# A change to a kernel

A Trainium2 kernel in raw Bass. Each change is traced through the code before it is run; then its result is given, and at the end why.

## The inputs

From the reference program:

~~~python
kernel_name = 'mk_cond_seq_d4_seqx_r4_2608f1'
~~~

The reference program's inputs, by name, type and shape:

~~~text
x: float32 [32, 64, 256]
cond_1024: float32 [32, 256]
mask_BxS_bf0: bool [32, 64]
L0_cond_w_adaln1: float32 [512, 256]
L0_cond_b_adaln1: float32 [512]
L0_cond_w_adaln2: float32 [512, 256]
L0_cond_b_adaln2: float32 [512]
L0_cond_wq: float32 [256, 256]
L0_cond_bq: float32 [256]
L0_cond_wk: float32 [256, 256]
L0_cond_bk: float32 [256]
L0_cond_wv: float32 [256, 256]
L0_cond_bv: float32 [256]
L0_cond_wo: float32 [256, 256]
L0_cond_bo: float32 [256]
L0_cond_w1: float32 [1024, 256]
L0_cond_b1: float32 [1024]
L0_cond_w2: float32 [256, 1024]
L0_cond_b2: float32 [256]
L1_cond_norm1_w: float32 [256]
L1_cond_norm1_b: float32 [256]
L1_cond_norm2_w: float32 [256]
L1_cond_norm2_b: float32 [256]
L1_cond_adaln1_W: float32 [256, 768]
L1_cond_adaln1_b: float32 [768]
L1_cond_adaln2_W: float32 [256, 768]
L1_cond_adaln2_b: float32 [768]
L1_cond_in_proj_W: float32 [256, 1024]
L1_cond_conv_w: float32 [512, 1, 4]
L1_cond_conv_b: float32 [512]
L1_cond_x_proj_W: float32 [512, 80]
L1_cond_dt_proj_W: float32 [16, 512]
L1_cond_dt_proj_b: float32 [512]
L1_cond_A_log: float32 [512, 32]
L1_cond_Dp: float32 [512]
L1_cond_out_proj_W: float32 [512, 256]
L1_cond_w1: float32 [256, 384]
L1_cond_w2: float32 [256, 384]
L1_cond_w3: float32 [384, 256]
L2_cond_Wqkv: float32 [256, 768]
L2_cond_Wproj: float32 [256, 256]
L2_cond_bproj: float32 [256]
L2_cond_W1: float32 [256, 1024]
L2_cond_b1: float32 [1024]
L2_cond_W2: float32 [1024, 256]
L2_cond_b2: float32 [256]
L2_cond_g1: float32 [256]
L2_cond_be1: float32 [256]
L2_cond_g2: float32 [256]
L2_cond_be2: float32 [256]
L2_cond_Wada: float32 [256, 1536]
L2_cond_bada: float32 [1536]
L3_cond_adaln_mamba_w: float32 [256, 768]
L3_cond_adaln_mamba_b: float32 [768]
L3_cond_adaln_mlp_w: float32 [256, 768]
L3_cond_adaln_mlp_b: float32 [768]
L3_cond_mlp_w1: float32 [256, 512]
L3_cond_mlp_w2: float32 [256, 512]
L3_cond_mlp_w3: float32 [512, 256]
L3_cond_fwd_in_w: float32 [256, 1024]
L3_cond_fwd_xproj_w: float32 [512, 640]
L3_cond_fwd_dt_bias: float32 [512]
L3_cond_fwd_A_log: float32 [512, 64]
L3_cond_fwd_D: float32 [512]
L3_cond_fwd_out_w: float32 [512, 256]
L3_cond_bwd_in_w: float32 [256, 1024]
L3_cond_bwd_xproj_w: float32 [512, 640]
L3_cond_bwd_dt_bias: float32 [512]
L3_cond_bwd_A_log: float32 [512, 64]
L3_cond_bwd_D: float32 [512]
L3_cond_bwd_out_w: float32 [512, 256]
~~~

## The kernel

This version passes the check below. Parts that the changes do not touch are left out, as marked.

~~~python
import itertools
from contextlib import ExitStack
import numpy as np
import concourse.bass as bass
from concourse import mybir
P = 128
D = 256
KC = D // P
BATCH, SEQ = 32, 64
TOKENS = BATCH * SEQ
T = 512
NBLK = TOKENS // T
BB = T // SEQ
# ... lines 14 to 19 left out
DC = DI // P
SCALED = 3
EPS = 1e-5
VECTORS = [
# ... lines 24 to 26 left out
    ("L1_cond_adaln1_b", 6), ("L1_cond_adaln2_b", 6), ("L1_cond_conv_b", 4),
# ... lines 28 to 37 left out
VCONV = _at
NVEC = _at + 16
SITES = [
    dict(w="L0_cond_w_adaln1", at=0, b="L0_cond_b_adaln1", scale=0, shift=2, gate=None, norm=None, silu=False),
    dict(w="L0_cond_w_adaln2", at=0, b="L0_cond_b_adaln2", scale=0, shift=2, gate=None, norm=None, silu=False),
    dict(w="L1_cond_adaln1_W", at=0, b="L1_cond_adaln1_b", scale=2, shift=0, gate=4,
         norm=("L1_cond_norm1_w", "L1_cond_norm1_b"), silu=True),
    dict(w="L1_cond_adaln2_W", at=0, b="L1_cond_adaln2_b", scale=2, shift=0, gate=4,
         norm=("L1_cond_norm2_w", "L1_cond_norm2_b"), silu=True),
    dict(w="L2_cond_Wada", at=0, b="L2_cond_bada", scale=2, shift=0, gate=4,
         norm=("L2_cond_g1", "L2_cond_be1"), silu=True),
    dict(w="L2_cond_Wada", at=6, b="L2_cond_bada", scale=8, shift=6, gate=10,
         norm=("L2_cond_g2", "L2_cond_be2"), silu=True),
    dict(w="L3_cond_adaln_mamba_w", at=0, b="L3_cond_adaln_mamba_b", scale=2, shift=0, gate=4, norm=None, silu=False),
    dict(w="L3_cond_adaln_mlp_w", at=0, b="L3_cond_adaln_mlp_b", scale=2, shift=0, gate=4, norm=None, silu=False),
]
SCALE, SHIFT, GATE = range(3)
ATTN = {
    0: dict(bq="L0_cond_bq", bk="L0_cond_bk", bv="L0_cond_bv", bo="L0_cond_bo",
            b1="L0_cond_b1", b2="L0_cond_b2", gated=False),
    2: dict(bq=None, bk=None, bv=None, bo="L2_cond_bproj", b1="L2_cond_b1", b2="L2_cond_b2", gated=True),
}
DIRS = ("fwd_", "bwd_")
RUNS = 2 * NBLK
# ... lines 62 to 71 left out
def pipe_jobs3(r):
# ... lines 73 to 95 left out
    if head:
        jobs += [(f"dt{j}", DC, 3) for j in range(DC)] + [("bc", DC, 3 if closes(r) else 15)]
# ... lines 98 to 102 left out
def pipe_jobs1(r):
    head, tail = r < RUNS - 1, r >= 2 and r % 2 == 0
    first, gated = r % 2 == 1 and head, r >= 3 and r % 2 == 1 or r == RUNS
# ... lines 106 to 109 left out
    if norms:
        jobs += [("mean", KC, 3 if gated or tail and head else 10)]
    if head and r % 2 == 0:
        jobs += [("bc", DC, 3)]
    if r == RUNS:
        jobs += [("var", KC, 10)]
    if gated:
        jobs += [(f"gate{j}", KC, 3) for j in range(HIDDEN1)]
    if r < RUNS and norms:
        jobs += [("var", KC, 3 if tail or gated and not first else 16)]
    if gated and not first:
        jobs += [(f"up{j}", KC, 3) for j in range(HIDDEN1)]
    if first:
        jobs += [(f"in{j}", KC, 7) for j in range(DC - 1)] + [("in3", KC, 14 if gated else 12), ("bc", DC, 3)]
        jobs += [(f"up{j}", KC, 3) for j in range(HIDDEN1)] if gated else []
    if head:
        jobs += [(f"dt{j}", 1, 4) for j in range(DC)]
    if gated:
# ... lines 128 to 145 left out
    def read(self, name, later):
        return self.piece(name, self.at[name][1] - 1) + later
# ... lines 148 to 156 left out
                step = s * DC + (10 if s % (states * together) == 0 else 9) + j
                self.adds.setdefault(step, []).append((s, j))
PIPES = {1: Pipe(32, 2, pipe_jobs1, 1, lambda r: 2 if r % 2 else 12 if r >= 2 else 28),
         3: Pipe(64, 1, pipe_jobs3, 2, lambda r: 2 if r >= 3 and r % 2 else 13 if r >= 1 else 3)}
SKIPS = (17, 19, 21, 23)
def pipe_steps1():
    pe, act, dve, pool = [], [], [], []
    for r in range(-1, RUNS + 1):
        head, tail = r < RUNS - 1, r >= 2 and r % 2 == 0
        first, gated = r % 2 == 1 and head, r >= 3 and r % 2 == 1 or r == RUNS
        norms = tail or r % 2 == 1 and r > 0
        pe += [f"{job[0]}@{r}" for job in pipe_jobs1(r)]
        a, v, g = [], [], []
        if 0 <= r < RUNS:
            g += ["skip0", "skip1"]
        if tail:
            a += ["yt"]
            v += ["yt"] + [f"ytb{j}" for j in range(DC)] + ["out0", "x0", "out1", "x1"]
        if head and r % 2 == 0:
            a += ["silu_x"]
        if norms:
            a += ["square"]
            v += ["mean", "normed"]
            g += ["scaled", "h"]
        if head and r % 2 == 0:
            a += ["bc"]
        if r == RUNS:
            a += ["var", "rstd"]
        ups = [f"up{j}" for j in range(HIDDEN1)] if gated else []
        if gated:
            a += [f"gate{j}" for j in range(HIDDEN1)] + ([] if first else ["silu_g"])
        if not first:
            v += ups
# ... lines 190 to 197 stand in the diff
            g += ["soft0", "product0", "soft1", "product1"]
        if gated:
            v += ["down0", "end0", "down1", "end1"]
        if 0 <= r and r % 2 == 0 and head:
            a += ["silu_z"]
            v += [f"z{j}" for j in range(DC)]
        if head:
            a += ["bt", "dtx0", "dtx1"]
            v += ["dtx2", "dtx3"]
        for to, names in ((act, a), (dve, v), (pool, g)):
            to += [f"{n}@{r}" for n in names]
    return pe, act, dve, pool
def pipe_steps3():
    pe, act, dve, pool = [], [], [], []
    for r in range(-1, RUNS + 1):
        run, head = 0 <= r < RUNS, r < RUNS - 1
        pe += [f"{job[0]}@{r}" for job in pipe_jobs3(r)]
        a, v, g = [], [], []
        if run:
            g += ["skip0", "skip1"]
        if r >= 1:
            a += ["yt"]
            v += ["yt"] + (["down1", "end1"] if r >= 3 and r % 2 else [])
            v += [f"ytb{j}" for j in range(DC)] + ["out0", "x0", "out1", "x1"]
        if run:
            v += ["z0", "z1"]
        if normalises(r):
            a += ["square", "var", "rstd"]
            v += ["mean"]
            g += ["added", "squares", "scaled", "h"]
        if run:
            v += ["z2", "z3"]
# ... lines 230 to 237 left out
        if closes(r):
            a += [f"gate{j}" for j in range(DC)] + ["silu_g"]
            v += [f"up{j}" for j in range(DC)]
        a += (["silu_x"] if head else []) + (["silu_z"] if run else [])
        if head:
            a += [f"abs{j}" for j in range(DC)] + ["exp", "ln", "bc", "bt", "dtx0", "dtx1"]
# ... lines 244 to 263 left out
def attention_steps(gated):
    pe, act, dve, pool = [], [], [], []
    for i in range(0 if gated else -1, NBLK + 1):
# ... lines 267 to 269 left out
        def sums(name):
            return [n for c in range(KC) for n in ([f"{name}{c}_gated"] if gated else []) + [f"{name}{c}"]]
# ... lines 272 to 324 left out
def build(nc, a, out, c_rows):
# ... lines 326 to 329 left out
    with ctx:
# ... lines 331 to 335 left out
        MOD = sb("modulation", [P, len(SITES), 3, KC, BATCH])
        VEC = sb("vectors", [P, NVEC])
# ... lines 338 to 351 left out
        WORK = sb("work", [P, 21504])
        PS = ctx.enter_context(nc.psum_tensor("psum", [P, 8, T], f32))
# ... lines 354 to 367 left out
        S = region(WORK, 14336, PAIRS, HEADS, SEQ)
# ... lines 369 to 379 left out
        Z1, XS1, XC1 = (region(WORK, o, DC, T) for o in (1024, 3072, 5120))
# ... lines 381 to 386 left out
        AHEAD = {
            1: dict(dt=(region(WORK, 7168, DC, T), region(WA, 4096, DC, T)),
# ... lines 389 to 394 left out
                    c=region(WA, 0, 2, 2, T), xs=XS1, soft=lambda r: SOFT1)}
# ... lines 396 to 420 left out
        W1 = dict(inp=region(WC, 0, KC, 2 * DI), bc=region(WC, 2048, DC, 80), dt=region(WC, 2368, DI),
                  out=region(WC, 2880, DC, D))
        WM1 = dict(w1=region(WC, 3904, KC, 384), w2=region(WC, 4672, KC, 384), w3=region(WC, 5440, HIDDEN1, D))
        W3 = dict(x=region(WC, 0, KC, DI), dt=region(WC, 1024, DC, DI), bc=region(WC, 3072, DC, P),
# ... lines 425 to 432 left out
        def vec(name, c):
            return ZERO[:, 0:1] if name is None else VEC[:, VCOL[name] + c:VCOL[name] + c + 1]
# ... lines 435 to 445 left out
        steps = {l: {e: Steps(sem(f"{e}_steps{l}"), n)
                     for e, n in zip(("pe", "act", "dve", "pool"), attention_steps(ATTN[l]["gated"]))} for l in ATTN}
# ... lines 448 to 453 left out
        scan_sems = {l: {n: sem(f"{n}{l}") for n in (
# ... lines 455 to 460 left out
            "skip_added",
# ... lines 462 to 465 left out
        def _(sp):
# ... lines 467 to 474 left out
            load(VEC[:, :], a["vectors"], dma_cond)
# ... lines 476 to 500 left out
            load(W1["bc"], xp, dma_w[1])
# ... lines 502 to 505 left out
            def c_row(l, r, rows):
                sp.wait_ge(pipe[l]["act"].semaphore, pipe[l]["act"].lead(f"bc@{r - 1}"))
# ... lines 508 to 533 left out
            def x_weights(r, s):
                load(W3["x"], inproj(r)[:, :, 0:DI], s)
                load(W3["dt"], xproj(r)[:, :, 0:DI], s)
                load(W3["bc"], xproj(r)[:, :, DI:DI + P], s)
# ... lines 538 to 553 left out
            after("pe", "bc@-1")
            x_weights(1, dma_wx)
            for p in range(RUNS * PIPES[3].states // 2):
# ... lines 557 to 561 left out
                if i == 30 and r + 2 < RUNS:
                    after("pe", f"bc@{r}")
# ... lines 564 to 575 left out
        def _(pe):
            def pipeline(l):
                pl, st, ss, buf = PIPES[l], pipe[l], scan_sems[l], AHEAD[l]
                mine = st["pe"]
                pe.wait_ge(dma_w[l], 16 * NW[l])
                def made(engine, name):
                    pe.wait_ge(st[engine].semaphore, st[engine].lead(name))
                reader = {}
                def claim(bank, *readers):
                    for engine, name in reader.get(bank, ()):
# ... lines 586 to 619 left out
                def tail(r, product, turn, by, yt, w, loaded=None):
# ... lines 621 to 623 left out
                    def gated(k):
# ... lines 625 to 630 left out
                    for c in range(KC):
                        yield from product(f"out{c}", [by("dve", f"x{c}")], chunk(w, c),
                                           [YG[:, k, :] for k in range(DC)], gated)
# ... lines 634 to 644 left out
                def beside1(r):
                    product, turn, by = jobs_of(r)
                    head, ends = r < RUNS - 1, r >= 2 and r % 2 == 0
                    norm1, gated = r % 2 == 1 and head, r >= 3 and r % 2 == 1 or r == RUNS
                    norms = ends or r % 2 == 1 and r > 0
                    nb = (r + 1) // 2 % NBLK if r % 2 else r // 2 - 1
                    xs = [XS1[:, k, :] for k in range(DC)]
                    h = [H[:, k, :] for k in range(KC)]
                    h2 = [H1B[:, k, :] for k in range(KC)]
                    def low_rank():
                        yield from product("bc", [by("act", "bc")], [W1["bc"][:, k, :] for k in range(DC)], xs,
                                           first(lambda: made("act", f"silu_x@{r}")), 80)
# ... lines 657 to 662 left out
                    if r < RUNS:
                        if gated:
# ... lines 665 to 677 left out
                    if gated and not norm1:
                        yield from up()
                    if norm1:
                        for j in range(DC):
                            yield from product(f"in{j}", [by("dve", f"conv{j}_7")], chunk(W1["inp"], j), h,
                                               first(lambda: h_made(r)))
                        yield from low_rank()
                        if gated:
                            yield from up()
                    if head:
                        for j in range(DC):
                            yield from product(f"dt{j}", [by("dve", f"dt{j}")], [W1["dt"][0:32, j * P:(j + 1) * P]],
                                               [XDBL[0:32, :]], first(lambda: made("act", f"bc@{r}")))
                    if gated:
# ... lines 692 to 698 left out
                    if head:
                        yield from turn("bt", [by("act", "bt")], lambda: made("act", f"bc@{r}"),
                                        [XDBL[0:80, t * P:(t + 1) * P] for t in range(TT)], 80, 80)
                        yield from scaled_inputs(r, turn, by)
                def beside3(r):
# ... lines 704 to 734 left out
                    if normalises(r):
                        yield from average("mean", "mean", "added")
# ... lines 737 to 752 left out
                    if head:
                        for j in range(DC):
                            yield from product(f"dt{j}", [by("dve", f"dt{j}")], chunk(W3["dt"], j), xs,
                                               first(lambda: made("act", f"silu_x@{r}")))
                        yield from product("bc", [by("act", "bc")], [W3["bc"][:, k, :] for k in range(DC)], xs)
# ... lines 758 to 761 left out
                    if head:
                        yield from turn("bt", [by("act", "bt")], lambda: made("act", f"bc@{r}"),
# ... lines 764 to 766 left out
                def scan_input(q):
# ... lines 768 to 770 left out
                    if j == 0:
                        if n == 0:
                            made("dve", f"dtx3@{r - 1}")
                        pe.wait_ge(ss["scaled_ready"], s + 1)
                    if q >= LOOKAHEAD:
                        pe.wait_ge(ss["state_ready"], q - LOOKAHEAD + 1)
# ... lines 777 to 781 left out
                    last.then_inc(ss["input_ready"], 1)
                def add_up(s, j):
# ... lines 784 to 788 left out
                    if j == 0:
                        pe.wait_ge(ss["prod_ready"], s + 1)
# ... lines 791 to 796 left out
                    if j == DC - 1:
                        last.then_inc(ss["sum_done"], 1)
                def add_skip(r, j):
# ... lines 800 to 804 left out
                    if j == DC - 1:
                        last.then_inc(ss["skip_added"], 1)
# ... lines 807 to 809 left out
                for q in range(-LOOKAHEAD, max(pl.adds) + 1):
                    if q + LOOKAHEAD < pl.scans:
                        scan_input(q + LOOKAHEAD)
                    for s, j in pl.adds.get(q, ()):
# ... lines 814 to 826 left out
            def attention(l, following, preceding=None):
                st = steps[l]
                mine = st["pe"]
                def made(engine, name):
                    pe.wait_ge(st[engine].semaphore, st[engine].lead(name))
                reader = {}
                def claim(bank, *readers):
                    for semaphore, count in reader.get(bank, ()):
                        pe.wait_ge(semaphore, count)
                    reader[bank] = readers
                def site_sums(s, bank):
# ... lines 838 to 840 left out
                    for kind, first in enumerate((site["scale"], site["shift"], site["gate"])):
# ... lines 842 to 853 left out
                for i in range(-1 if l == 0 else 0, NBLK + 1):
# ... lines 855 to 857 left out
                    def ahead(second, last):
                        name = second if l == 0 else last
                        while i == NBLK and name and pipe[l + 1]["pe"].next < pipe[l + 1]["pe"].place[f"{name}@-1"]:
                            next(following)
# ... lines 862 to 872 left out
                    def average(name, bank, reads, added):
                        product(name, bank, reads, [MEAN[:, :]], [added[:, 0, :]])
# ... lines 875 to 959 left out
                    ahead("in1", "in1")
# ... lines 961 to 975 left out
                    ahead("in3", "in3")
# ... lines 977 to 996 left out
                    ahead(None, "bc")
# ... lines 998 to 1010 left out
                    ahead(None, "dtx3")
# ... lines 1012 to 1018 left out
                    ahead("bt", None)
# ... lines 1020 to 1046 left out
            for _ in last:
                pass
        @block.scalar
        def _(act):
# ... lines 1051 to 1056 left out
            f(CSILU[:, :, :], COND[:, :, :], ACT.Silu).then_inc(cond_silu_ready, 1)
            act.wait_ge(const_ready, 1)
            def pipeline(l):
                pl, st, ss, buf = PIPES[l], pipe[l], scan_sems[l], AHEAD[l]
                mine = st["act"]
                def made(engine, name):
                    act.wait_ge(st[engine].semaphore, st[engine].lead(name))
# ... lines 1064 to 1067 left out
                def copy_sums(r, yt, done):
                    yield 9
                    made("pe", f"dtx3@{r - 2}")
                    act.wait_ge(ss["sum_done"], r * pl.states)
# ... lines 1072 to 1077 left out
                    f(SQ, XC, ACT.Square).then_inc(done("square"), 1)
                def deviation(r, plan, rstd, done):
                    yield plan.read("var", 2)
                    made("pe", f"var@{r}")
                    f(rstd, rstd, ACT.Ln, bias=EPSC[:, 0:1]).then_inc(done("var"), 1)
                    made("act", f"var@{r}")
                    f(rstd, rstd, ACT.Exp, scale=-0.5).then_inc(done("rstd"), 1)
                def gate(r, tensor, at, last, name, done, copied="act"):
                    yield at
                    made(copied, f"{last}@{r}")
                    tables(SILU)
                    f(tensor, tensor, ACT.Silu).then_inc(done(name), 1)
                    tables(EXP_LN)
                def magnitude(r, plan, bank, bias, j, done, free=None):
                    yield plan.read(f"dt{j}", 2)
                    made("pe", f"dt{j}@{r}")
                    if free:
                        made("dve", free)
                    f(buf["soft"](r)[:, j, :], bank[f"dt{j}"], ACT.Abs, bias=bias).then_inc(done(f"abs{j}"), 1)
                def scaled_inputs(r, plan, bank, done):
                    for t in (0, 1):
                        yield plan.read(f"dtx{t}", 2)
                        made("pe", f"dtx{t}@{r}")
                        f(buf["dtx"][(r + 1) % 2][:, t, :], bank[f"dtx{t}"], ACT.Copy).then_inc(done(f"dtx{t}"), 1)
                def beside1(r):
                    plan, bank, done = jobs_of(r)
                    head, ends = r < RUNS - 1, r >= 2 and r % 2 == 0
                    norm1, gated = r % 2 == 1 and head, r >= 3 and r % 2 == 1 or r == RUNS
                    norms = ends or r % 2 == 1 and r > 0
                    def silu_x(at, source, ready):
                        yield at
                        ready()
                        tables(SILU)
# ... lines 1111 to 1119 stand in the diff
                        made("pe", f"bc@{r}")
                        if r >= 0:
# ... lines 1122 to 1128 stand in the diff
                        yield from copy_sums(r, YT1(r), done)
                    if head and r % 2 == 0:
                        yield from silu_x(25, XC1, added)
                    if norms:
                        yield from square(r, plan, done)
                    if head and r % 2 == 0:
                        yield from low_rank()
                    if r == RUNS:
                        yield from deviation(r, plan, bank["var"], done)
                    if gated:
                        for j in range(HIDDEN1):
                            yield plan.read(f"gate{j}", 2)
                            made("pe", f"gate{j}@{r}")
                            f(SG1(r)[:, j, :], bank[f"gate{j}"], ACT.Copy).then_inc(done(f"gate{j}"), 1)
                        if not norm1:
                            yield from gate(r, SG1(r), plan.read("gate2", 4), "gate2", "silu_g", done)
# ... lines 1145 to 1150 stand in the diff
                        for i in range(2):
                            two = slice(2 * i, 2 * i + 2)
                            for j in (2 * i, 2 * i + 1):
                                yield from magnitude(r, plan, bank, vec("L1_cond_dt_proj_b", j), j, done,
                                                     f"up2@{r}" if gated and j == 0 else None)
                            yield plan.read(f"dt{2 * i + 1}", 4)
                            made("act", f"abs{2 * i + 1}@{r}")
                            f(SOFT1[:, two, :], SOFT1[:, two, :], ACT.Exp, scale=-1.0).then_inc(done(f"exp{i}"), 1)
                            yield plan.read(f"dt{2 * i + 1}", 5)
                            made("act", f"exp{i}@{r}")
                            f(SOFT1[:, two, :], SOFT1[:, two, :], ACT.Ln, bias=ONEC[:, 0:1]).then_inc(done(f"ln{i}"), 1)
                    if 0 <= r and r % 2 == 0 and head:
                        yield from gate(r, Z1, plan.read("z3", 5), "z3", "silu_z", done, "dve")
                    if head:
                        yield plan.read("bt", 2)
                        made("pe", f"bt@{r}")
                        f(buf["b"][(r + 1) % 2], bank["bt"][:, 0:TT * 80].rearrange(
                            "p (t n) -> p t n", t=TT)[:, :, 16:48], ACT.Copy).then_inc(done("bt"), 1)
                        yield from scaled_inputs(r, plan, bank, done)
                def beside3(r):
                    plan, bank, done = jobs_of(r)
                    run, head = 0 <= r < RUNS, r < RUNS - 1
                    def copy(name, dst):
                        yield plan.read(name, 2)
                        made("pe", f"{name}@{r}")
                        f(dst, bank[name], ACT.Copy).then_inc(done(name), 1)
                    if r >= 1:
                        yield from copy_sums(r, YT3, done)
                    if normalises(r):
                        yield from square(r, plan, done)
                        yield from deviation(r, plan, bank["var"], done)
                    if closes(r):
                        for j in range(DC):
# ... lines 1184 to 1188 left out
                    if closes(r):
                        made("act", f"gate3@{r}")
                        f(SG3, SG3, ACT.Silu).then_inc(done("silu_g"), 1)
                    if head:
                        made("dve", f"in3@{r}")
                        f(XS3, XS3, ACT.Silu).then_inc(done("silu_x"), 1)
                    if run:
                        made("dve", f"z3@{r}")
                        f(Z3, Z3, ACT.Silu).then_inc(done("silu_z"), 1)
                    tables(EXP_LN)
                    if head:
                        pre = DIRS[(r + 1) % 2]
                        for j in range(DC):
                            yield from magnitude(r, plan, bank, vec(f"L3_cond_{pre}dt_bias", j), j, done,
# ... lines 1203 to 1205 left out
                        f(buf["soft"](r), buf["soft"](r), ACT.Exp, scale=-1.0).then_inc(done("exp"), 1)
                        yield plan.read("dt3", 6)
                        made("act", f"exp@{r}")
                        f(buf["soft"](r), buf["soft"](r), ACT.Ln, bias=ONEC[:, 0:1]).then_inc(done("ln"), 1)
                        yield plan.read("bc", 2)
                        made("pe", f"bc@{r}")
                        if r >= 0:
                            act.wait_ge(crow_out[3], 16 * (r + 1))
                        f(BCROW, bank["bc"], ACT.Copy).then_inc(done("bc"), 1)
# ... lines 1215 to 1220 left out
                def decay_of(q):
# ... lines 1222 to 1226 left out
                    if q >= DECAYS:
                        act.wait_ge(ss["state_ready"], q - DECAYS + 1)
# ... lines 1229 to 1231 left out
                    f(seqs[:, :, lo:lo + SEQ - 1], dts[:, :, lo:lo + SEQ - 1], ACT.Exp,
                      scale=rate).then_inc(ss["decay_ready"], 1)
                def scale_input(s, t):
                    r, n = divmod(s, pl.states)
                    if t == 0 and s >= INPUTS:
                        act.wait_ge(ss["input_ready"], (s - INPUTS + 1) * DC)
# ... lines 1238 to 1242 left out
                    weight = buf["b"][r % 2][:, t, n:n + 1]
                    if t < SCALED:
                        f(buf["scaled"][s % INPUTS][t], buf["dtx"][r % 2][:, t, :], ACT.Copy, scale=weight)
                    else:
                        f(buf["diagonal"][s % INPUTS], IDENT[:, :], ACT.Copy,
                          scale=weight).then_inc(ss["scaled_ready"], 1)
# ... lines 1249 to 1266 left out
            def attention(l, following, preceding=None):
# ... lines 1268 to 1270 left out
                for i in range(-1 if l == 0 else 0, NBLK + 1):
                    now, mlp, nxt = 0 <= i < NBLK, i >= 1, i < NBLK
                    def made(engine, name):
                        act.wait_ge(st[engine].semaphore, st[engine].lead(f"{name}@{i}"))
                    def done(name):
                        return mine.sem(f"{name}@{i}")
                    def ahead(second, last):
                        name = second if l == 0 else last
                        while i == NBLK and name and pipe[l + 1]["act"].next < pipe[l + 1]["act"].place[f"{name}@-1"]:
                            next(following)
# ... lines 1281 to 1283 left out
                    def project(name, dst, bank):
                        for c in range(KC):
                            made("pe", f"{name}{c}")
                            f(dst[:, c, :], PS[:, bank + c, :], ACT.Identity,
                              bias=vec(cfg["b" + name], c)).then_inc(done(f"{name}{c}"), 1)
# ... lines 1289 to 1291 left out
                    def rsqrt(name, bank, rstd):
                        made("pe", f"{name}_var")
                        f(rstd, PS[:, bank, :], ACT.Ln, bias=EPSC[:, 0:1]).then_inc(done(f"{name}_var"), 1)
                        made("act", f"{name}_var")
                        f(rstd, rstd, ACT.Exp, scale=-0.5).then_inc(done(f"{name}_rstd"), 1)
                    def values(half, bank):
                        made("pe", f"v{half}")
                        for r in range(2):
                            last = f(VBD[64 * r:64 * r + 64, half * 4:half * 4 + 4, :, r, :],
                                     PS[64 * r:64 * r + 64, bank, :].rearrange(
                                         "p (b h d) -> p b h d", b=4, h=HEADS // 2), ACT.Copy)
                        last.then_inc(done(f"v{half}"), 1)
                    def exps(p):
                        made("dve", f"sub{p}")
                        f(S[:, p, :, :], S[:, p, :, :], ACT.Exp).then_inc(done(f"exp{p}"), 1)
                    def turned(p):
                        made("pe", f"tr{p}")
                        f(PT[:, p % 2, :, :], PS[:, 2:4, :].rearrange("p a (h n) -> p (a h) n", n=P),
                          ACT.Copy).then_inc(done(f"pt{p}"), 1)
                    def outputs(p):
                        made("pe", f"av{p}")
                        for c in range(KC):
                            last = f(AO[:, c, p * P:(p + 1) * P], PS[:, 4, c * P:(c + 1) * P],
                                     ACT.Identity, bias=vec(cfg["bv"], c))
                        last.then_inc(done(f"o{p}"), 1)
                    def gelus(*chunks):
                        tables(GELU)
                        for j in chunks:
                            made("pe", f"up{j}")
                            f(G[l][:, j, :], PS[:, (6, 7, 5)[j % 3], :], ACT.Gelu,
                              bias=vec(cfg["b1"], j)).then_inc(done(f"gelu{j}"), 1)
                        tables(EXP_LN)
                    behind("yt")
# ... lines 1325 to 1330 stand in the diff
                    if now:
                        project("q", Q, 2)
                    if nxt:
                        square("next", NEXT_A[0], NEXT_A[1])
                    behind("rstd")
                    if mlp:
                        rsqrt("ln2", 7, LN_A[2])
                    if now:
                        if i == 0:
                            act.wait_ge(vbd_zeroed, 1 + l // 2)
                        values(0, 4)
                        values(1, 2)
                    if nxt:
                        rsqrt("next", 4, NEXT_A[2])
# ... lines 1345 to 1351 stand in the diff
                        exps(1)
                        turned(0)
                    if mlp:
                        gelus(4, 5, 6, 7)
                    ahead("silu_x", None)
                    if now:
                        exps(2)
                        outputs(0)
                        turned(1)
                        exps(3)
                        outputs(1)
                        turned(2)
                        outputs(2)
                        turned(3)
                        outputs(3)
                    if l == 0 and i == 1:
                        act.wait_ge(dma_rates, 16 * 3)
                        f(A1[:, :, :], A1[:, :, :], ACT.Exp)
                        f(A3[:, :, :, :], A3[:, :, :, :], ACT.Exp)
                        act.drain()
                        f(A1[:, :, :], A1[:, :, :], ACT.Copy, scale=-1.0)
                        f(A3[:, :, :, :], A3[:, :, :, :], ACT.Copy, scale=-1.0)
                        act.drain()
            second, last = pipeline(1), pipeline(3)
            attention(0, second)
            while next(second) != "tail":
                pass
            attention(2, last, second)
            for _ in last:
                pass
        @block.vector
        def _(dve):
            v = nc.vector
# ... lines 1385 to 1388 left out
            def pipeline(l):
                pl, st, ss, buf = PIPES[l], pipe[l], scan_sems[l], AHEAD[l]
                mine = st["dve"]
                def made(engine, name):
                    dve.wait_ge(st[engine].semaphore, st[engine].lead(name))
# ... lines 1394 to 1397 left out
                def by_sequence(ap):
                    return ap.rearrange("p (b s) -> p b s", s=SEQ)
                def zero_first(q):
                    col = SEQ - 1 if q // pl.steps % 2 else 0
                    v.memset(by_sequence(buf["decay"][q % DECAYS])[:, :, col:col + 1], 0.0).then_inc(ss["zeroed"], 1)
                def gated(r, plan, bank, done, name, total, c, b, site):
# ... lines 1404 to 1406 left out
                    product, x = by_sequence(bank[name]), X[:, c, b * T:(b + 1) * T]
                    v.tensor_tensor(product, product, gate, ALU.mult).then_inc(done(name), 1)
# ... lines 1409 to 1411 left out
                def tail(r, plan, bank, done, yt, z, z_made, b, between=()):
                    yield 9
                    made("pe", f"dtx3@{r - 2}")
                    dve.wait_ge(ss["sum_done"], r * pl.states)
# ... lines 1416 to 1418 left out
                    yield from between
                    for j in range(DC):
                        yield plan.read(f"ytb{j}", 3)
                        made("pe", f"ytb{j}@{r}")
                        made("act", z_made)
                        v.tensor_tensor(YG[:, j, :], bank[f"ytb{j}"], z[:, j, :], ALU.mult).then_inc(done(f"ytb{j}"), 1)
                    for c in range(KC):
                        yield from gated(r, plan, bank, done, f"out{c}", f"x{c}", c, b, 2 * l)
                def centre(r, plan, bank, done, nb):
                    yield plan.read("mean", 3)
                    made("pe", f"mean@{r}")
                    v.tensor_tensor(XC, X[:, :, nb * T:(nb + 1) * T],
                                    bank["mean"].unsqueeze(1).broadcast_to([P, KC, T]),
                                    ALU.subtract).then_inc(done("mean"), 1)
                def normed(r, plan, bank, done):
                    yield plan.read("var", 5)
                    made("act", f"rstd@{r}")
                    made("pool", f"scaled@{r}")
                    v.tensor_tensor(XC, XC, bank["var"].unsqueeze(1).broadcast_to([P, KC, T]),
                                    ALU.mult).then_inc(done("normed"), 1)
                def rectify(r, plan, bank, done, bias):
                    for j in range(DC):
                        yield plan.read(f"dt{j}", 4)
                        made("act", f"abs{j}@{r}")
                        v.tensor_scalar(buf["dt"][(r + 1) % 2][:, j, :], bank[f"dt{j}"], vec(bias, j), 0.0,
                                        ALU.add, ALU.max).then_inc(done(f"dt{j}"), 1)
                def scaled_inputs(r, plan, bank, done):
                    for t in (2, 3):
                        yield plan.read(f"dtx{t}", 3)
                        made("pe", f"dtx{t}@{r}")
                        v.tensor_copy(buf["dtx"][(r + 1) % 2][:, t, :], bank[f"dtx{t}"]).then_inc(done(f"dtx{t}"), 1)
                def convolve(r, plan, bank, done, j):
                    x = by_sequence(bank[f"in{j}"])
                    for shift in range(4):
                        col = VCONV + j * 4 + 3 - shift
                        weight = VEC[:, col:col + 1]
                        yield plan.read(f"in{j}", 3 + shift)
# ... lines 1456 to 1471 stand in the diff
                            v.scalar_tensor_tensor(out=to[:, :, inside], in0=of, scalar=weight, in1=plus[:, :, inside],
                                                   op0=ALU.mult, op1=ALU.add).then_inc(done(f"conv{j}_{i}"), 1)
                def beside1(r):
                    plan, bank, done = jobs_of(r)
                    head, ends = r < RUNS - 1, r >= 2 and r % 2 == 0
                    norm1, mlp = r % 2 == 1 and head, r >= 3 and r % 2 == 1 or r == RUNS
                    norms = ends or r % 2 == 1 and r > 0
                    nb = (r + 1) // 2 % NBLK if r % 2 else r // 2 - 1
                    if ends:
                        yield from tail(r, plan, bank, done, YT1(r), Z1, f"silu_z@{r - 2}", nb)
                    if norms:
                        yield from centre(r, plan, bank, done, nb)
                        yield from normed(r, plan, bank, done)
                    if norm1:
                        for j in range(DC):
                            yield from convolve(r, plan, bank, done, j)
                    if mlp:
                        for j in range(HIDDEN1):
                            yield plan.read(f"up{j}", 3)
                            made("pe", f"up{j}@{r}")
                            made("act", f"silu_g@{r}")
                            v.tensor_tensor(GLU1(r)[:, j, :], SG1(r)[:, j, :], bank[f"up{j}"],
                                            ALU.mult).then_inc(done(f"up{j}"), 1)
                    if head:
                        yield from rectify(r, plan, bank, done, "L1_cond_dt_proj_b")
                    if mlp:
                        for c in range(KC):
                            yield from gated(r, plan, bank, done, f"down{c}", f"end{c}", c, r // 2 - 1, 3)
                    if 0 <= r and r % 2 == 0 and head:
                        for j in range(DC):
                            yield plan.read(f"z{j}", 3)
                            made("pe", f"z{j}@{r}")
# ... lines 1504 to 1508 left out
                def beside3(r):
# ... lines 1510 to 1518 left out
                    def close(c, b):
                        yield from gated(r, plan, bank, done, f"down{c}", f"end{c}", c, b, 7)
# ... lines 1521 to 1543 left out
                    if closes(r):
                        for j in range(DC):
                            yield plan.read(f"up{j}", 3)
                            made("pe", f"up{j}@{r}")
                            made("act", f"silu_g@{r}")
                            v.tensor_tensor(GLU3[:, j, :], SG3[:, j, :], bank[f"up{j}"],
                                            ALU.mult).then_inc(done(f"up{j}"), 1)
# ... lines 1551 to 1563 left out
                for q in range(pl.scans):
                    s, j = divmod(q, DC)
                    r, step = divmod(q, pl.steps)
                    dve.wait_ge(ss["input_ready"], q + 1)
                    dve.wait_ge(ss["decay_ready"], q + 1)
                    if j == 0 and s >= RING:
                        dve.wait_ge(ss["sum_done"], s - RING + 1)
                    if step < DECAYS:
                        dve.wait_ge(ss["zeroed"], r * DECAYS + step + 1)
                    along = slice(None, None, -1) if r % 2 else slice(None)
                    v.tensor_tensor_scan(buf["ring"][s % RING][:, j, along], buf["decay"][q % DECAYS][:, along],
                                         PS[:, 4 + q % LOOKAHEAD, along], 0.0, ALU.mult,
                                         ALU.add).then_inc(ss["state_ready"], 1)
                    soon = q + DECAYS - 1
                    if q > 0 and soon < pl.scans and soon % pl.steps < DECAYS:
                        dve.wait_ge(ss["state_ready"], q)
# ... lines 1580 to 1588 left out
            def attention(l, following, preceding=None):
                cfg, st = ATTN[l], steps[l]
                mine = st["dve"]
                site = lambda k: 2 * l + k if cfg["gated"] else None
# ... lines 1593 to 1598 left out
                def site_made(s, bank):
                    s_, b_ = SITES[s], PS[:, bank, :]
                    dve.wait_ge(mods_psum, s + 1)
                    for kind, first in ((SHIFT, s_["shift"]), (GATE, s_["gate"]), (SCALE, s_["scale"])):
# ... lines 1603 to 1605 left out
                        last = v.tensor_tensor(MOD[:, s, kind, :, :],
                                               b_[:, kind * KC * BATCH:(kind + 1) * KC * BATCH].rearrange(
                                                   "p (c n) -> p c n", c=KC),
                                               VEC[:, c:c + KC].unsqueeze(2).broadcast_to([P, KC, BATCH]), ALU.add)
# ... lines 1610 to 1613 left out
                    if s_["norm"]:
                        wcol, bcol = (VEC[:, VCOL[n]:VCOL[n] + KC].unsqueeze(2).broadcast_to([P, KC, BATCH])
                                      for n in s_["norm"])
                        product = TMP_A[:, 0:KC * BATCH].rearrange("p (c n) -> p c n", c=KC)
                        v.tensor_tensor(product, MOD[:, s, SCALE, :, :], bcol, ALU.mult)
                        dve.drain()
                        v.tensor_tensor(MOD[:, s, SHIFT, :, :], MOD[:, s, SHIFT, :, :], product, ALU.add)
                        v.tensor_tensor(MOD[:, s, SCALE, :, :], MOD[:, s, SCALE, :, :], wcol, ALU.mult)
# ... lines 1622 to 1625 left out
                for i in range(-1 if l == 0 else 0, NBLK + 1):
                    now, mlp, nxt = 0 <= i < NBLK, i >= 1, i < NBLK
                    upcoming = 2 * l if i + 1 < NBLK else 2 * l + 2
                    def made(engine, name, at=i):
                        dve.wait_ge(st[engine].semaphore, st[engine].lead(f"{name}@{at}"))
                    def done(name):
                        return mine.sem(f"{name}@{i}")
                    def ahead(second, last):
                        name = second if l == 0 else last
                        while i == NBLK and name and pipe[l + 1]["dve"].next < pipe[l + 1]["dve"].place[f"{name}@-1"]:
                            next(following)
# ... lines 1637 to 1639 left out
                    def residual(total, source, at, c, bank, bias, gate):
                        x = X[:, c, (i - 1) * T:i * T]
                        made("pe", f"{source}{c}", at)
                        if gate is None:
                            v.scalar_tensor_tensor(out=x, in0=PS[:, bank, :], scalar=bias, in1=x,
                                                   op0=ALU.add, op1=ALU.add).then_inc(done(f"{total}{c}"), 1)
                            return
                        by_sequence = MOD[:, gate, GATE, c, (i - 1) * BB:i * BB].unsqueeze(2).broadcast_to([P, BB, SEQ])
                        v.scalar_tensor_tensor(out=seqs(PS[:, bank, :]), in0=seqs(PS[:, bank, :]), scalar=bias,
                                               in1=by_sequence, op0=ALU.add,
                                               op1=ALU.mult).then_inc(done(f"{total}{c}_gated"), 1)
# ... lines 1651 to 1658 left out
                    def normed(name, h, rstd):
                        made("act", f"{name}_rstd")
                        made("dve", f"{name}_scaled")
                        v.tensor_tensor(h, h, rstd.unsqueeze(1).broadcast_to([P, KC, T]),
                                        ALU.mult).then_inc(done(f"{name}_normed"), 1)
# ... lines 1664 to 1667 left out
                    def seen(p):
# ... lines 1669 to 1671 left out
                        v.scalar_tensor_tensor(
                            out=s, in0=PS[:, 0:2, :].rearrange("p c (h m) -> p (c h) m", m=SEQ),
                            scalar=float(HD) ** -0.5, in1=add.unsqueeze(1).broadcast_to([P, HEADS, SEQ]),
                            op0=ALU.mult, op1=ALU.add).then_inc(done(f"seen{p}"), 1)
# ... lines 1676 to 1691 left out
                    if mlp:
                        for c, bank in enumerate((7, 3)):
                            residual("x", "proj", i - 1, c, bank, vec(cfg["bo"], c), site(0))
                        made("dve", "x1")
                        add_chunks("ln2_added", X[:, :, (i - 1) * T:i * T], LN_A[1])
                        ahead("conv0_7", "in1")
# ... lines 1698 to 1702 left out
                    if mlp:
                        centre("ln2", LN_A[0], 5, i - 1)
                        ahead("conv1_3", "in3")
# ... lines 1706 to 1708 left out
                    if mlp:
                        made("act", "ln2_square")
                        add_chunks("ln2_squares", LN_A[1], LN_A[1])
                        v.tensor_tensor(both(H2), both(LN_A[0]), wide(2 * l + 1, SCALE, i - 1),
                                        ALU.mult).then_inc(done("ln2_scaled"), 1)
# ... lines 1714 to 1718 left out
                    if now:
                        if i == 0:
                            if l == 0:
                                dve.wait_ge(dma_mask, 16 * 2)
                                v.tensor_scalar(KEYADD[:, :, :], KEYU8[:, :, :], -3e38, 10.0, ALU.mult, ALU.mult)
# ... lines 1724 to 1730 left out
                    ahead("dt3", "dtx3")
                    if now:
                        rest(0)
                    if nxt:
                        v.tensor_tensor(both(NEXT_A[0]), both(NEXT_A[0]), wide(upcoming, SCALE, (i + 1) % NBLK),
                                        ALU.mult).then_inc(done("next_scaled"), 1)
# ... lines 1737 to 1765 left out
                    if mlp:
                        for c in range(KC):
                            residual("end", "down", i, c, 5 + c, vec(cfg["b2"], c), site(1))
# ... lines 1769 to 1773 left out
            for _ in last:
                pass
        @block.gpsimd
        def _(pool):
# ... lines 1778 to 1784 left out
            def pipeline(l):
                pl, st, ss, buf = PIPES[l], pipe[l], scan_sems[l], AHEAD[l]
                mine = st["pool"]
                halves = (slice(0, 2), slice(2, 4))
                def made(engine, name):
                    pool.wait_ge(st[engine].semaphore, st[engine].lead(name))
# ... lines 1791 to 1794 left out
                def skip(r, done):
                    at = VCOL["L1_cond_Dp" if l == 1 else f"L3_cond_{DIRS[r % 2]}D"]
                    for i, two in enumerate(halves):
                        yield 4 + 4 * i
                        made("pe", f"bc@{r - 1}")
                        made("pool", f"product1@{r - 1}")
                        g.tensor_tensor(buf["xs"][:, two, :], buf["xs"][:, two, :],
                                        VEC[:, at + 2 * i:at + 2 * i + 2].unsqueeze(2).broadcast_to([P, 2, T]),
                                        ALU.mult).then_inc(done(f"skip{i}"), 1)
                def add_halves(name, of, done):
                    g.tensor_tensor(SQ[:, 0, :], of[:, 0, :], of[:, 1, :], ALU.add).then_inc(done(name), 1)
                def norm(r, plan, done, site, to, nb, free, later=None):
                    if l == 3:
                        yield plan.read("out1", 4)
                        made("dve", f"x1@{r}")
                        add_halves("added", X[:, :, nb * T:(nb + 1) * T], done)
# ... lines 1811 to 1815 left out
                    g.tensor_tensor(sequences(XC), sequences(XC), wide(site, SCALE, nb),
                                    ALU.mult).then_inc(done("scaled"), 1)
# ... lines 1818 to 1829 left out
                def multiply(r, i, done):
                    dt, two = buf["dt"][(r + 1) % 2], halves[i]
                    made("pool", f"soft{i}@{r}")
                    g.tensor_tensor(buf["soft"](r)[:, two, :], dt[:, two, :], buf["xs"][:, two, :],
                                    ALU.mult).then_inc(done(f"product{i}"), 1)
# ... lines 1835 to 1838 left out
                    def done(name):
                        return mine.sem(f"{name}@{r}")
# ... lines 1841 to 1856 left out
                    def done(name):
                        return mine.sem(f"{name}@{r}")
# ... lines 1859 to 1876 left out
                for s in range(RUNS * pl.states):
                    if s % 2 == 0:
                        pool.wait_ge(c_loaded[l][s // 2 % 2], 16 * (s // 4 + 1))
                    pool.wait_ge(ss["state_ready"], s * DC + DC)
                    state = buf["ring"][s % RING]
                    g.tensor_tensor(state, state, buf["c"][:, s // 2 % 2, s % 2, :].unsqueeze(1).broadcast_to([P, DC, T]),
                                    ALU.mult).then_inc(ss["prod_ready"], 1)
# ... lines 1884 to 1892 left out
            def attention(l, preceding=None):
# ... lines 1894 to 1898 left out
                for i in range(NBLK):
                    def made(engine, name):
                        pool.wait_ge(st[engine].semaphore, st[engine].lead(f"{name}@{i}"))
                    def spread_keys(p):
                        for c in range(KC):
                            if p == 0:
                                made("act", f"k{c}")
                            for r in range(2):
                                o = (2 * p + r) * SEQ
                                last = g.tensor_tensor(
                                    KBD[:, p % 2, c, r, :].rearrange("p (h m) -> p h m", m=SEQ),
                                    KF[:, c, o:o + SEQ].unsqueeze(1).broadcast_to([P, HPC, SEQ]),
                                    HMASK[:, :].unsqueeze(2).broadcast_to([P, HPC, SEQ]), ALU.mult)
                        last.then_inc(mine.sem(f"kbd{p}@{i}"), 1)
                    def normalise(p):
                        made("dve", f"inverse{p}")
                        g.tensor_tensor(S[:, p, :, :], S[:, p, :, :],
                                        inverse[:, p, :].unsqueeze(2).broadcast_to([P, HEADS, SEQ]),
                                        ALU.mult).then_inc(mine.sem(f"norm{p}@{i}"), 1)
# ... lines 1918 to 1939 left out
            for _ in last:
# ... lines 1941 to 1974 left out
~~~

## The check

Each version is built for the chip and then run in the instruction-level simulator with its race detector on. The run must end, and the outputs must be finite and agree with the reference within bounds. A version can fail by a data race, a semaphore race, a deadlock, NaN or inf, wrong values, a read of memory that it has not written, or a refusal by the build. The simulator fills memory that was never written with NaN and refuses most reads of bytes that still belong to an earlier tile.

## Change 1, to the kernel above

~~~diff
--- before.py
+++ after.py
@@ -190,8 +190,8 @@
         if r < RUNS and norms:
             a += ["var", "rstd"]
         if first:
-            v += [f"conv{j}_{i}" for j in range(DC) for i in (0, 1, 3, 2, 4, 5, 6, 7)] + ups
-            a += (["silu_g"] if gated else []) + ["silu_x", "bc"]
+            v += [f"conv{j}_{i}" for j in range(DC) for i in (1, 3, 2, 4, 5, 6, 7)] + ups
+            a += [f"tap{j}" for j in range(DC)] + (["silu_g"] if gated else []) + ["silu_x", "bc"]
         if head:
             a += ["abs0", "abs1", "exp0", "ln0", "abs2", "abs3", "exp1", "ln1"]
             v += [f"dt{j}" for j in range(DC)]
@@ -1111,9 +1111,7 @@
                         if gated and r < RUNS:
                             made("act", f"gate2@{r}")
                             f(SG1(r), SG1(r), ACT.Silu).then_inc(done("silu_g"), 1)
-                        for j in range(DC):
-                            last = f(XS1[:, j, :], source[:, j, :], ACT.Silu, bias=vec("L1_cond_conv_b", j))
-                        last.then_inc(done("silu_x"), 1)
+                        f(XS1, source, ACT.Silu).then_inc(done("silu_x"), 1)
                         tables(EXP_LN)
                     def low_rank():
                         yield plan.read("bc", 2)
@@ -1122,7 +1120,8 @@
                             act.wait_ge(crow_out[1], 16 * (r + 1))
                         f(XDBL[0:80, :], bank["bc"][0:80, :], ACT.Copy).then_inc(done("bc"), 1)
                     def added():
-                        act.wait_ge(ss["skip_added"], r + 1)
+                        if r >= 0:
+                            act.wait_ge(ss["skip_added"], r + 1)
                     def convolved():
                         made("dve", f"conv3_7@{r}")
                     if ends:
@@ -1145,6 +1144,13 @@
                     if r < RUNS and norms:
                         yield from deviation(r, plan, bank["var"], done)
                     if norm1:
+                        for j in range(DC):
+                            yield plan.read(f"in{j}", 2)
+                            made("pe", f"in{j}@{r}")
+                            added()
+                            col = VCONV + j * 4 + 3
+                            f(XS1[:, j, :], bank[f"in{j}"], ACT.Identity, scale=VEC[:, col:col + 1],
+                              bias=vec("L1_cond_conv_b", j)).then_inc(done(f"tap{j}"), 1)
                         yield from silu_x(plan.read("in3", 7), XS1, convolved)
                         yield from low_rank()
                     if head:
@@ -1325,6 +1331,7 @@
                     if now:
                         project("k", KF, 0)
                     behind("square")
+                    ahead("tap1", None)
                     if mlp:
                         square("ln2", LN_A[0], LN_A[1])
                     ahead(None, "silu_x")
@@ -1345,7 +1352,7 @@
                     if now:
                         exps(0)
                     behind("silu_g")
-                    ahead(None, "bc")
+                    ahead("tap3", "bc")
                     if mlp:
                         gelus(0, 1, 2, 3)
                     if now:
@@ -1456,16 +1463,16 @@
                         totals = (XS1[:, j, :], XC1[:, j, :])
                         if shift == 0:
                             made("pe", f"in{j}@{r}")
-                            if r >= 0:
-                                dve.wait_ge(ss["skip_added"], r + 1)
-                            v.tensor_scalar(totals[0], bank[f"in{j}"], weight, None,
-                                            ALU.mult).then_inc(done(f"conv{j}_0"), 1)
-                            v.tensor_scalar(by_sequence(totals[1])[:, :, SEQ - 1:SEQ], x[:, :, SEQ - 1:SEQ], weight, None,
-                                            ALU.mult).then_inc(done(f"conv{j}_1"), 1)
+                            v.tensor_scalar(by_sequence(totals[1])[:, :, SEQ - 1:SEQ], x[:, :, SEQ - 1:SEQ], weight,
+                                            vec("L1_cond_conv_b", j), ALU.mult,
+                                            ALU.add).then_inc(done(f"conv{j}_1"), 1)
                             continue
                         for d in (1, 0) if shift == 1 else (0, 1):
                             i = 2 * shift + d
-                            made("dve", f"conv{j}_{ {2: 3, 3: 0, 5: 3}.get(i, i - 2) }@{r}")
+                            if i == 3:
+                                made("act", f"tap{j}@{r}")
+                            else:
+                                made("dve", f"conv{j}_{ {2: 3, 5: 3}.get(i, i - 2) }@{r}")
                             to, plus = by_sequence(totals[d]), by_sequence(totals[0 if i == 3 else d])
                             inside = slice(0, SEQ - shift) if d else slice(shift, SEQ)
                             of = x[:, :, shift:SEQ] if d else x[:, :, 0:SEQ - shift]
~~~

### Trace

1. The hunks, in order.
- `pipe_steps1`: the dve list loses `conv{j}_0`; the act list gains `tap0..tap3` before `silu_g`, `silu_x`, `bc`.
- act `silu_x`: four biased Silus become one unbiased Silu over all of `XS1`.
- act `added()`: the wait on `skip_added` is skipped for r = -1.
- act `beside1`, `norm1` branch: four Identity activations read PSUM `bank["in{j}"]`, with scale `VEC[:, col]` and bias `conv_b`, write `XS1[:, j, :]`, and increment `tap{j}`.
- act `attention`: new `ahead("tap1", None)`; `ahead(None, "bc")` becomes `ahead("tap3", "bc")`.
- dve `convolve`: `conv{j}_0` and its `skip_added` wait are removed; `conv{j}_1` gains the bias; step i = 3 waits on act `tap{j}`.

2. Names against program order. `first` and `norm1` are both `r % 2 == 1 and head`, so r = -1, 1, ..., 13 with RUNS = 16. The act code runs `deviation`, taps 0 to 3, `silu_x` (with `silu_g` inside when gated), then `low_rank`. The list reads var, rstd, tap0..3, silu_g, silu_x, bc. The dve code issues i = 1, then (3, 2), (4, 5), (6, 7), as its list says. Both counts line up.

3. Values. The tap gives XS1 = w3·x + b on all 512 columns; steps 2, 4, 6 add shifted terms to it.
- For XC1, column 63 of each sequence gets w3·x + b from `conv{j}_1`. Columns 0 to 62 come from i = 3 with `plus = totals[0]`, so they inherit b once.
- Step 3 is issued before step 2, and step 2 waits on `conv{j}_3`, so XS1 is read before the forward taps alter it.
- The Silu without bias is then right for both sources.

4. Legality. ACTIVATE takes `[128,1]` pointer scale and bias and a PSUM input. `tensor_scalar` now has two pointer scalars, both from `VEC`, hence one dtype. The single Silu has 2048 free elements in SBUF, under the 64K limit. The name `tap1@-1` exists in the act list because r = -1 is `first`. The `added` that the taps call is defined in the same `beside1` scope.

5. The removed wait on `skip_added`. It guarded the first write of XS1 against the PE's skip add. The first writer is now the tap, which calls `added()` with the same count r + 1 (2 at r = 1, 14 at r = 13). The dve writes of XS1 start at i = 2, behind i = 3, behind the tap. That hazard stays closed.
- `conv{j}_1` writes XC1 and has also lost this wait. At r = 1 the last act read of XC1 is `silu_x@0`. The dve `rectify` at r = 0 waited on act `abs{j}@0`, which is later in the act list, so that count covers it.
- At r = -1 no skip add precedes the tap, and the old dve code carried the same `r >= 0` guard.

6. Release of the bank. The PE claims `in{j}` with `[by("dve", f"conv{j}_7")]` only. Is the new act reader covered? `conv{j}_3` waits on `tap{j}`, 5 waits on 3, and 7 waits on 5. So `conv{j}_7` complete implies the tap complete, and the next PE write into that bank is ordered.

7. Two readers of one bank. After the change both engines gate their first access to `bank["in{j}"]` on the same event.
- act: `made("pe", f"in{j}@{r}")`, `added()`, then the Identity reads the whole bank, 128 partitions × 512 fp32.
- dve, shift 0: `made("pe", f"in{j}@{r}")`, then `v.tensor_scalar(..., x[:, :, SEQ - 1:SEQ], ...)` with `x = by_sequence(bank[f"in{j}"])`. It reads columns 63, 127, ..., 511 of the same bank on all four quadrants.
- Does anything order `tap{j}` against `conv{j}_1`? The shift 0 branch ends in `continue` with no wait on act. The only wait on `tap{j}` stands under `i == 3`, one instruction later. The tap waits on no dve name.

8. Indirect order, by trips.
- r = 1, j = 0: before `conv0_1` the dve runs `normed`, which waits on act `rstd@1`, the step just before `tap0`. This does not reach the tap. On the act side, the waits are PE `in0@1` and `skip_added >= 2`, both PE events. The PE reaches `in0@1` through `h_made`, which precedes `conv0_1`. Neither access is behind the other.
- r = 1, j = 1: the dve has seen `tap0` through `conv0_3`, but not `tap1`. The act has seen PE `in1@1`; a claim on that bank names earlier readers, never `conv1_1@1`. The pair is open again, and likewise for j = 2, 3.
- r = 13, the last such trip: the same lines, the same open pairs.
- r = -1: the engines run these steps inside `attention(0)` at i = NBLK. The dve advances with `ahead("conv0_7", "in1")`, the act with `ahead("tap1", None)`, which issues `tap0` and `tap1`. Attention waits interleave here and some lines are left out, so this trip may be ordered by accident. The trips from r = 1 are printed in full for these accesses.
- The `yield` values (2 for the tap, 3 + shift for the dve) only place instructions within each engine's stream. They are no cross-engine order.

9. Is read against read a fault? The Trainium skill, "PSUM — Partial Sum Buffer", states that a ScalarE read and a VectorE read on one bank × quadrant at once raise `PSUM_COLLISION`, whether or not the columns overlap, and that the guard must go by bank × quadrant rather than by address. The neighbouring code keeps such readers apart: `rectify` reads `bank["dt{j}"]` only after `made("act", f"abs{j}@{r}")`, the act read of that bank. The new pair has no such wait, in raw Bass where no layer adds one.

10. Deadlock at r = -1. The act now issues `tap0` and `tap1` after `project("k")` and before `square("ln2")`; at i = NBLK `now` is false. They need PE `in0@-1` and `in1@-1`, which `ahead("in1", "in1")` issues. The dve blocks at `conv0_3` until `tap0`, right after `ln2_added`. `tap0` comes before act `ln2_square`, which needs the dve's later `centre("ln2")`, so this order is acyclic.
- `ahead("conv1_3", "in3")` issues `conv1_1`, `conv1_3` and `conv1_2`; `conv1_3` needs `tap1`, which also comes before act `ln2_square`.
- `ahead("tap3", "bc")` issues `tap2` and `tap3` after `rsqrt("ln2")`, which needs `ln2_squares` from the dve. The dve lines between are partly left out, as are the PE lines around `ahead("in3", "in3")`, so this part cannot be fully traced. No cycle appears in the printed lines.

11. Weighing. Names, values, operands, the XS1 hazard and the bank release all close on printed lines. A hang at the attention boundary is only a possibility resting on omitted lines. The unordered pair, act `tap{j}` and dve `conv{j}_1` on `bank["in{j}"]`, stands in the printed code on every odd trip from r = 1 at the latest, independent of schedule. The forecast is a PSUM bank conflict reported as a data race; the remaining doubt is whether the detector counts two reads as a conflict.

Verdict before the run: it fails with a data race (chance of passing: 30 in 100).

### Result

The version failed with a data race.

~~~text
PsumBankConflict: PSUM bank conflict (core 0): Activation READ(psum) and the earlier DVE READ(psum) both use PSUM bank 0, partitions 0-31, and nothing orders them: the earlier instruction is DVE instruction #197 and engine Activation is only synchronized with DVE instructions through #185.
Prior Instruction I-46679 : DVE TensorScalarPtr wait:S[pe_pipe1]>=1 out=[dt.float32@work_set+5183:[[21504, 128], [64, 8]]] in=[dt.float32@psum_set+63:[[4096, 128], [64, 8]], dt.float32@vectors_set+121:[[134, 128], [1, 1]], dt.float32@vectors_set+46:[[134, 128], [1, 1]]] op0=AluOpType.mult reverse0=False op1=AluOpType.add reverse1=False apply_transpose=False is_tensor_scalar_addr=False is_scalar_tensor_tensor=False is_tensor_tensor_scan=False negate_second_output=False  update:S[dve_pipe1]++1
Current Instruction I-35231 : ACT Activation wait:S[pe_pipe1]>=1 out=[dt.float32@work_set+3072:[[21504, 128], [1, 512]]] in=[dt.float32@psum_set:[[4096, 128], [1, 512]], dt.float32@vectors_set+46:[[134, 128], [1, 1]], dt.float32@vectors_set+121:[[134, 128], [1, 1]], 0] func=ActivationFunctionType.Identity  update:S[act_pipe1]++1
~~~

## Trying a fix

Step 7 of the trace found this fault. The earlier reader, DVE #197, is `conv0_1`: psum offset 63, `[64, 8]`, vectors 121 and 46. The later reader is `tap0`, all 512 columns of bank 0. Both wait only for `S[pe_pipe1]>=1`, and Activation knows DVE only through #185. `conv{j}_1` must wait for `tap{j}`, for every j.

~~~diff
--- before.py
+++ after.py
@@ -1464,4 +1464,5 @@
                         if shift == 0:
                             made("pe", f"in{j}@{r}")
+                            made("act", f"tap{j}@{r}")
                             v.tensor_scalar(by_sequence(totals[1])[:, :, SEQ - 1:SEQ], x[:, :, SEQ - 1:SEQ], weight,
                                             vec("L1_cond_conv_b", j), ALU.mult,
@@ -1710,5 +1711,5 @@
                     if mlp:
                         centre("ln2", LN_A[0], 5, i - 1)
-                        ahead("conv1_3", "in3")
+                        ahead("conv1_1", "in3")
                     if nxt:
                         centre("next", NEXT_A[0], 4, (i + 1) % NBLK)
~~~

Every DVE read of `bank["in{j}"]` now follows the tap, which also restores the `skip_added` order for `conv{j}_1`. The new risk is a deadlock: at the boundary `conv1_1` would wait for `tap1`. The try also ends that `ahead` at `conv1_1`. Left-out lines and stream order keep some doubt, but the DVE already needed the same taps one step later, so a pass is likely. Chance of passing: 82 in 100.

The patched version passed the check.

The run confirms that `tap{j}` and `conv{j}_1` no longer collide. The added wait cures that fault, though the version was not run on a chip. The try said that `conv{j}_1` must wait for `tap{j}`; the bank rule asks only that the two reads be ordered, in either direction, and the other direction was not tried. The wait under `i == 3` is now redundant. The pass does not prove that the `ahead("conv1_1", "in3")` hunk was needed.

## Why change 1 failed

The deciding rule comes from the Trainium skill, "PSUM — Partial Sum Buffer": two engines on one bank × quadrant must be ordered, reads against reads included. Before the change VectorE alone read `bank[f"in{j}"]`, behind the matmul. A chip would be harmed when the two reads overlap: that page reports `PSUM_COLLISION`, status 1004 and wrong read data (not run on a chip).

The trace in hindsight. Steps 2, 5 and 8 miscount the trips: `TOKENS` is 2048 and `T` is 512, so `NBLK` is 4 and `RUNS` is 8, not 16. The odd trips are r = -1, 1, 3, 5; the last is r = 5, where the `skip_added` count of step 5 is 6, not 14 at r = 13. The forecast does not rest on these numbers. Step 7 found the pair and step 9 supplied the rule. Step 8 left r = -1 open as possibly "ordered by accident", because lines are left out; the message settles that it is not, since the conflict comes at r = -1, j = 0. The failing run did not reach the later trips of step 8. Step 11 doubted whether two reads count as a conflict; they do. Step 10 rested on left-out lines, and the failing version stopped before a hang could show. The patched version ran to the end, but with a changed `ahead` line, so it does not test step 10's order as it stood.

To carry over. When one read of a PSUM bank moves to another engine in raw Bass, list every remaining reader of that bank and check that the moved read is ordered against each read by another engine that touches the same quadrant. A shared wait on the matmul does not order the two readers.
